# A change to a kernel

A Trainium2 kernel in raw Bass. Each change is traced through the code before it is run; then its result is given, and at the end why.

## The inputs

The reference program's inputs, by name, type and shape:

~~~text
r_dense_x: float32 [512, 128]
ids: int32 [512, 26]
tbl_0: float32 [1250, 128]
tbl_1: float32 [12500, 128]
tbl_2: float32 [1250, 128]
tbl_3: float32 [1000, 128]
tbl_4: float32 [1250, 128]
tbl_5: float32 [1250, 128]
tbl_6: float32 [125000, 128]
tbl_7: float32 [12500, 128]
tbl_8: float32 [1250, 128]
tbl_9: float32 [1000, 128]
tbl_10: float32 [1000, 128]
tbl_11: float32 [1250, 128]
tbl_12: float32 [1000, 128]
tbl_13: float32 [12500, 128]
tbl_14: float32 [12500, 128]
tbl_15: float32 [12500, 128]
tbl_16: float32 [12500, 128]
tbl_17: float32 [1250, 128]
tbl_18: float32 [12500, 128]
tbl_19: float32 [12500, 128]
tbl_20: float32 [1250, 128]
tbl_21: float32 [1250, 128]
tbl_22: float32 [1000, 128]
tbl_23: float32 [1250, 128]
tbl_24: float32 [1250, 128]
tbl_25: float32 [1000, 128]
W_top1: float32 [479, 512]
b_top1: float32 [512]
W_top2: float32 [512, 256]
b_top2: float32 [256]
W_top3: float32 [256, 1]
~~~

## The kernel

This version passes the check below.

~~~python
from contextlib import ExitStack
import concourse.bass as bass
from concourse import mybir
F32 = mybir.dt.float32
F32R = mybir.dt.float32r
I32 = mybir.dt.int32
ALU = mybir.AluOpType
ACT = mybir.ActivationFunctionType
P = 128
TILES = 4
BATCH = TILES * P
FIELDS = 26
SLOTS = FIELDS + 1
D = 128
VOCAB = [1250, 12500, 1250, 1000, 1250, 1250, 125000, 12500, 1250, 1000, 1000, 1250, 1000,
         12500, 12500, 12500, 12500, 1250, 12500, 12500, 1250, 1250, 1000, 1250, 1250, 1000]
EARLY_FIELDS = [3, 9, 10, 12, 22, 25]
LATE_FIELDS = [0, 2, 4, 5, 8, 11]
ONEHOT_FIELDS = EARLY_FIELDS + LATE_FIELDS
GATHER_FIELDS = [f for f in range(FIELDS) if f not in ONEHOT_FIELDS]
SLOT_FIELDS = EARLY_FIELDS + [FIELDS] + LATE_FIELDS + GATHER_FIELDS
NE = len(EARLY_FIELDS)
NL = len(LATE_FIELDS)
NO = len(ONEHOT_FIELDS)
NG = len(GATHER_FIELDS)
DENSE = NE
KNOWN = NO + 1
COUPLES = -(-NO // 2)
EARLY_COUPLES = NE // 2
CHUNKS = [-(-VOCAB[ONEHOT_FIELDS[2 * c]] // 125) for c in range(COUPLES)]
FIELDS_OF = [min(2, NO - 2 * c) for c in range(COUPLES)]
CHUNK0 = [sum(CHUNKS[:c]) for c in range(COUPLES + 1)]
MAX_CHUNKS = max(CHUNKS)
assert all(VOCAB[f] <= P * CHUNKS[i // 2] for i, f in enumerate(ONEHOT_FIELDS))
HELD = 5
WIDE = 3
HELD_TILES = 2
RING = 7
AHEAD = 3
SPREAD = 2
ACT_ROWS = {1: [7], 2: [7], 3: [9], 4: [9]}
FIRST_GROUPS = [range(0, 4), range(4, 6)]
GROUPS = [range(0, 4), range(4, 8), range(8, 12), range(12, 14)]
NGROUPS = len(GROUPS)
NFIRST = len(FIRST_GROUPS)
assert FIRST_GROUPS[-1].stop == NL and GROUPS[-1].stop == NG
JQ = P // 4
PARTS = 4
GRAM_AFTER = [1, 3, 5, 7]
QB = JQ // 2
H1 = 512
H2 = 256
N1 = H1 // P
N2 = H2 // P
N1_DVE = N1 // 2
WARM = [1, 1, 1, 2]
PACKS = [
    (16, 0, [(1, 0, 8), (0, 1, 16)]),
    (8, 0, [(1, 0, 8), (0, 1, 8)]),
    (24, 0, [(1, 0, 3), (0, 1, 24)]),
    (4, 0, [(8, 8, 3), (1, 0, 4), (0, 1, 4)]),
    (2, 0, [(4, 4, 6), (1, 0, 2), (0, 1, 2)]),
    (1, 0, [(2, 2, 13)]),
    (26, 24, [(0, 1, 2)]),
]
PACKED_AFTER = {0: 0, 2: 1, 6: 2}
def pack_order():
    order = []
    for g0, f0, dims in PACKS:
        box = [(f0, g0)]
        for step_g, step_f, count in dims:
            box = [(f + n * step_f, g + n * step_g) for f, g in box for n in range(count)]
        order += box
    return order
PAIRS = SLOTS * (SLOTS - 1) // 2
assert sorted(pack_order()) == [(f, g) for f in range(SLOTS) for g in range(f + 1, SLOTS)]
PAIR_CHUNKS = -(-PAIRS // P)
def by_act(c, k):
    return k in ACT_ROWS.get(c, [])
def rows_made(c, k, act):
    return sum(by_act(a, b) == act for a in range(c + 1) for b in range(CHUNKS[a] if a < c else k + 1))
def row_place(t, i):
    return NL + t % HELD_TILES * NG + i
def slot(i):
    return i if i < NE else i + 1
def build(nc, ids_gather, ids_onehot, xt, tabs, tables, w1, w2, small, out):
    with ExitStack() as ctx:
        def sb(name, shape, dt=F32):
            return ctx.enter_context(nc.sbuf_tensor(name, shape, dt))
        def sem(name):
            return ctx.enter_context(nc.semaphore(name))
        ident = sb("ident", [P, P])
        pick = sb("pick", [2 * SPREAD, 2 * SPREAD], F32R)
        row_ids = sb("row_ids", [P, 2, MAX_CHUNKS])
        ids_rows = sb("ids_rows", [P, NL + TILES * NG], I32)
        row_ids_neg = sb("row_ids_neg", [P, 2, MAX_CHUNKS])
        ids_flat = sb("ids_flat", [2 * SPREAD, BATCH], F32R)
        ids_wide = sb("ids_wide", [P, WIDE, 2, BATCH])
        table = sb("table", [P, HELD, MAX_CHUNKS, D])
        high = sb("high", [P, 2, 2, MAX_CHUNKS, D], F32R)
        low = sb("low", [P, 2, 2, MAX_CHUNKS, D], F32R)
        onehot = sb("onehot", [P, RING, 2, BATCH], F32R)
        rows = sb("rows", [P, NL + HELD_TILES * NG, D])
        zeros = sb("zeros", [P, 2 * P])
        known = sb("known", [P, KNOWN, BATCH])
        vecs = sb("vecs", [P, 2, P, SLOTS])
        dots = sb("dots", [P, SLOTS, 32])
        pairs = sb("pairs", [P, PAIR_CHUNKS * P])
        pairs_t = sb("pairs_t", [P, PAIR_CHUNKS, P])
        w1_sb = sb("w1_sb", [P, PAIR_CHUNKS + 1, H1])
        w2_sb = sb("w2_sb", [P, N1, H2])
        small_sb = sb("small_sb", [P, N1 + 2 * N2])
        h1 = sb("h1", [P, N1, P])
        h2 = sb("h2", [P, N2, P])
        y = sb("y", [1, BATCH])
        ids_in = w2_sb[0:2 * SPREAD, 0:2, :].rearrange("p n m -> p (n m)").bitcast(I32)
        b1_sb = small_sb[:, 0:N1]
        b2_sb = small_sb[:, N1:N1 + N2]
        w3_sb = small_sb[:, N1 + N2:]
        turn_ps = ctx.enter_context(nc.psum_tensor("turn_ps", [P, 2, 512], F32))
        look_ps = ctx.enter_context(nc.psum_tensor("look_ps", [P, 2, 512], F32))
        gram_ps = ctx.enter_context(nc.psum_tensor("gram_ps", [P, 2, 512], F32))
        mlp_ps = ctx.enter_context(nc.psum_tensor("mlp_ps", [P, 2, 512], F32))
        ids_first_landed, ids_rest_landed, ids_in_landed = sem("ids_first_landed"), sem("ids_rest_landed"), sem("ids_in_landed")
        x_landed = sem("x_landed")
        table_landed = [sem(f"table_landed{i}") for i in range(NO)]
        wx_landed, w1_landed, w2_landed, small_landed = sem("wx_landed"), sem("w1_landed"), sem("w2_landed"), sem("small_landed")
        first_landed = [sem(f"first_landed{u}") for u in range(NFIRST)]
        rows_landed = [sem(f"rows_landed{u}") for u in range(NGROUPS)]
        blank = sem("blank")
        zeros_ready = sem("zeros_ready")
        consts_ready = sem("consts_ready")
        pick_ready = sem("pick_ready")
        flat_ready = sem("flat_ready")
        wide_made = sem("wide_made")
        wide_landed = [sem(f"wide_landed{c}") for c in range(SPREAD, COUPLES)]
        neg_ready = sem("neg_ready")
        dist_ready = sem("dist_ready")
        wide_ready = sem("wide_ready")
        high_ready = sem("high_ready")
        low_ready = sem("low_ready")
        onehot_ready = [sem("onehot_ready_dve"), sem("onehot_ready_act")]
        chunk_done = sem("chunk_done")
        look_saved = sem("look_saved")
        turned = sem("turned")
        turn_saved = sem("turn_saved")
        known_placed = sem("known_placed")
        wide_int = ids_wide[:].bitcast(I32)
        gram_done = sem("gram_done")
        dots_ready = sem("dots_ready")
        pairs_packed = sem("pairs_packed")
        pairs_turned = sem("pairs_turned")
        pairs_saved = [sem(f"pairs_saved{c}") for c in range(PAIR_CHUNKS)]
        h1_done = sem("h1_done")
        h1_saved = [sem("h1_saved_dve"), sem("h1_saved_act")]
        h2_done = sem("h2_done")
        h2_saved = [sem(f"h2_saved{m}") for m in range(N2)]
        y_done = sem("y_done")
        y_saved = sem("y_saved")
        out_landed = sem("out_landed")
        h_cols = [slice(n * P, (n + 1) * P) for n in range(4)]
        def wide_of(c):
            return (ids_wide if c < SPREAD else wide_int)[:, c % WIDE, 0:FIELDS_OF[c], samples(c)]
        def samples(c):
            return slice(0 if c < EARLY_COUPLES else P, BATCH)
        def look_banks(c):
            return mlp_ps if c % 2 == 0 else look_ps
        def pairs_bank(c):
            return gram_ps[:, c, 0:P] if c < 2 else look_ps[:, 1, 0:P]
        def high_of(i):
            return high[:, (i // 2) % 2, i % 2, 0:CHUNKS[i // 2], :]
        def low_of(i):
            return low[:, (i // 2) % 2, i % 2, 0:CHUNKS[i // 2], :]
        def table_of(i):
            return table[:, i % HELD, 0:CHUNKS[i // 2], :]
        def table_dma(eng, i):
            eng.dma_start(table_of(i).rearrange("p k d -> p (k d)"), tabs[i]).then_inc(table_landed[i], 16)
        block = ctx.enter_context(nc.Block())
        @block.sync
        def _(sp):
            sp.dma_start(ids_rows[:, 0:NL + NG], ids_gather[:, 0:NL + NG]).then_inc(ids_first_landed, 16)
            table_dma(sp, 0)
            sp.dma_start(ids_rows[:, NL + NG:], ids_gather[:, NL + NG:]).then_inc(ids_rest_landed, 16)
            table_dma(sp, 2)
            table_dma(sp, 3)
            table_dma(sp, 4)
            sp.dma_start(known[:, DENSE, :], xt).then_inc(x_landed, 16)
            def wide_dma(c):
                if c >= WIDE:
                    sp.wait_ge(onehot_ready[0], rows_made(c - WIDE, CHUNKS[c - WIDE] - 1, False))
                    sp.wait_ge(onehot_ready[1], rows_made(c - WIDE, CHUNKS[c - WIDE] - 1, True))
                n = FIELDS_OF[c] * BATCH
                sp.dma_start(wide_int[:, c % WIDE, 0:FIELDS_OF[c], :].rearrange("p f b -> p (f b)"),
                             ids_onehot[2 * c * BATCH:2 * c * BATCH + n].rearrange("(o n) -> o n", o=1)
                             .to_broadcast([P, n])).then_inc(wide_landed[c - SPREAD], 16)
            wide_dma(2)
            for i in range(HELD, NO):
                sp.wait_ge(low_ready, i - HELD + 1)
                table_dma(sp, i)
                if i in (6, 8, 10):
                    wide_dma(i // 2)
                if i == 7:
                    sp.dma_start(w1_sb[:, PAIR_CHUNKS, :], w1[:, PAIR_CHUNKS * H1:]).then_inc(wx_landed, 16)
            sp.dma_start(small_sb[:], small).then_inc(small_landed, 16)
            sp.dma_start(w1_sb[:, 0:PAIR_CHUNKS, :].rearrange("p c n -> p (c n)"), w1[:, 0:PAIR_CHUNKS * H1]
                         ).then_inc(w1_landed, 16)
            sp.dma_start(w2_sb[:].rearrange("p n m -> p (n m)"), w2).then_inc(w2_landed, 16)
            sp.wait_ge(y_saved, TILES)
            sp.dma_start(out.rearrange("b o -> o b"), y[:]).then_inc(out_landed, 16)
            sp.wait_ge(out_landed, 16)
        @block.gpsimd
        def _(pool):
            nc.gpsimd.memset(ident[:], 0.0).then_inc(blank, 1)
            pool.wait_ge(blank, 1)
            nc.gpsimd.affine_select(out=ident[:], in_=ident[:], compare_op=ALU.not_equal, fill=1.0, base=0,
                                    pattern=[[-1, P]], channel_multiplier=1).then_inc(consts_ready, 1)
            for i, n in enumerate((8, 10)):
                nc.gpsimd.iota(row_ids[:, i, 0:n], pattern=[[1, n]], base=0, channel_multiplier=n,
                               allow_small_or_imprecise_dtypes=True).then_inc(consts_ready, 1)
            for i, n in enumerate((8, 10)):
                nc.gpsimd.iota(row_ids_neg[:, i, 0:n], pattern=[[-1, n]], base=0, channel_multiplier=-n,
                               allow_small_or_imprecise_dtypes=True).then_inc(neg_ready, 1)
            def gather(field, at, place, landed):
                nc.gpsimd.indirect_dma_start(rows[:, place, :], None, tables[field],
                                             bass.IndirectOffsetOnAxis(ap=ids_rows[:, at:at + 1], axis=0)
                                             ).then_inc(landed, 16)
            pool.wait_ge(ids_first_landed, 16)
            for u in range(NFIRST):
                for i in FIRST_GROUPS[u]:
                    gather(LATE_FIELDS[i], i, i, first_landed[u])
            for t in range(TILES):
                if t == 1:
                    pool.wait_ge(ids_rest_landed, 16)
                for u in range(NGROUPS):
                    if t > 0:
                        pool.wait_ge(rows_landed[u], t * 16 * len(GROUPS[u]))
                    if t >= HELD_TILES:
                        pool.wait_ge(turned, NFIRST + (t - HELD_TILES) * NGROUPS + u + 1)
                    for i in GROUPS[u]:
                        gather(GATHER_FIELDS[i], NL + t * NG + i, row_place(t, i), rows_landed[u])
        @block.tensor
        def _(pe):
            def widen(c):
                if c >= 1:
                    pe.wait_ge(wide_ready, c)
                for f in range(2):
                    mm = nc.tensor.matmul(gram_ps[:, f, :], pick[:, 2 * c + f:2 * c + f + 1].to_broadcast([2 * SPREAD, P]),
                                          ids_flat[:], start=True, stop=True)
                mm.then_inc(wide_made, 1)
            def product(c, f, k, part, start, stop):
                return nc.tensor.matmul(look_banks(c)[:, f, samples(c)], part(2 * c + f)[:, k, :],
                                        onehot[:, (CHUNK0[c] + k) % RING, f, samples(c)], start=start, stop=stop)
            def row_made(c, k):
                if by_act(c, k):
                    pe.wait_ge(onehot_ready[1], rows_made(c, k, True))
                else:
                    pe.wait_ge(onehot_ready[0], rows_made(c, k, False))
            def look_up(c, between={}):
                n = CHUNKS[c]
                if c >= 2:
                    pe.wait_ge(look_saved, c - 1)
                for k in range(AHEAD):
                    row_made(c, k)
                    for f in range(FIELDS_OF[c]):
                        pe.wait_ge(high_ready, 2 * c + f + 1)
                        product(c, f, k, high_of, k == 0, False)
                for k in range(n):
                    if k + AHEAD < n:
                        row_made(c, k + AHEAD)
                        for f in range(FIELDS_OF[c]):
                            product(c, f, k + AHEAD, high_of, False, False)
                    for f in range(FIELDS_OF[c]):
                        pe.wait_ge(low_ready, 2 * c + f + 1)
                        mm = product(c, f, k, low_of, False, k == n - 1)
                    mm.then_inc(chunk_done, 1)
                    for step in between.get(k, ()):
                        step()
            def turn_first(u):
                if u >= 2:
                    pe.wait_ge(turn_saved, u - 1)
                pe.wait_ge(first_landed[u], 16 * len(FIRST_GROUPS[u]))
                for n, i in enumerate(FIRST_GROUPS[u]):
                    mm = nc.tensor.transpose(turn_ps[:, u % 2, n * P:(n + 1) * P], rows[:, i, :], ident[:])
                mm.then_inc(turned, 1)
            def turn(t, u):
                pe.wait_ge(turn_saved, t * NGROUPS + (NFIRST + u - 1))
                pe.wait_ge(rows_landed[u], t * (16 * len(GROUPS[u])) + 16 * len(GROUPS[u]))
                for n, i in enumerate(GROUPS[u]):
                    mm = nc.tensor.transpose(turn_ps[:, (NFIRST + u) % 2, n * P:(n + 1) * P],
                                             rows_at(t, i), ident[:])
                mm.then_inc(turned, 1)
            def rows_at(t, i):
                return rows[:, row_place(t, i), :]
            def warm(n):
                for _ in range(n):
                    nc.tensor.matmul(turn_ps[:, 0, 0:2 * P], zeros[:, 0:P], zeros[:], start=True, stop=True)
            def dense(t):
                if t == 0:
                    pe.wait_ge(look_saved, COUPLES - 1)
                    pe.wait_ge(x_landed, 16)
                    pe.wait_ge(wx_landed, 16)
                for n in range(N1):
                    nc.tensor.matmul(mlp_ps[:, n // N1_DVE, h_cols[n % N1_DVE]], w1_sb[:, PAIR_CHUNKS, n * P:(n + 1) * P],
                                     known[:, DENSE, bass.ts(t, P)], start=(n % N1_DVE == 0), stop=False,
                                     skip_group_check=True)
            def gram(t, part):
                pe.wait_ge(known_placed, t + 1)
                pe.wait_ge(turn_saved, t * NGROUPS + (NFIRST + NGROUPS))
                for bq in range(part * JQ // PARTS, (part + 1) * JQ // PARTS):
                    for j in range(4):
                        v = vecs[:, t % 2, j * JQ + bq, :]
                        q = bq % QB
                        mm = nc.tensor.matmul(gram_ps[32 * j:32 * j + SLOTS, bq // QB, q * SLOTS:(q + 1) * SLOTS],
                                              v, v, start=True, stop=True)
                if part == PARTS - 1:
                    mm.then_inc(gram_done, 1)
            def turn_pairs(t):
                for c in range(PAIR_CHUNKS):
                    if t == 0 and c == 2:
                        pe.wait_ge(look_saved, COUPLES)
                    pe.wait_ge(pairs_packed, t * PAIR_CHUNKS + (c + 1))
                    nc.tensor.transpose(pairs_bank(c), pairs[:, c * P:(c + 1) * P], ident[:]).then_inc(pairs_turned, 1)
            def layer1(t, sums):
                for c, n in sums:
                    pe.wait_ge(pairs_saved[c], t + 1)
                    mm = nc.tensor.matmul(mlp_ps[:, n // N1_DVE, h_cols[n % N1_DVE]], w1_sb[:, c, n * P:(n + 1) * P],
                                          pairs_t[:, c, :], start=False, stop=(c == PAIR_CHUNKS - 1),
                                          skip_group_check=True)
                    if c == PAIR_CHUNKS - 1 and n % N1_DVE == N1_DVE - 1:
                        mm.then_inc(h1_done, 1)
            def layer2(t, ns):
                for n in ns:
                    pe.wait_ge(h1_saved[n // N1_DVE], t * N1_DVE + n % N1_DVE + 1)
                    for m in range(N2):
                        mm = nc.tensor.matmul(look_ps[:, m, 0:P], w2_sb[:, n, m * P:(m + 1) * P],
                                              h1[:, n, :], start=(n == 0), stop=(n == N1 - 1))
                        if n == N1 - 1:
                            mm.then_inc(h2_done, 1)
            def layer3(t):
                for m in range(N2):
                    pe.wait_ge(h2_saved[m], t + 1)
                    mm = nc.tensor.matmul(look_ps[0:1, 0, P:2 * P], w3_sb[:, m:m + 1], h2[:, m, :],
                                          start=(m == 0), stop=(m == N2 - 1))
                mm.then_inc(y_done, 1)
            pe.wait_ge(zeros_ready, 1)
            warm(WARM[0])
            pe.wait_ge(pick_ready, 1)
            pe.wait_ge(flat_ready, 1)
            widen(0)
            warm(WARM[1])
            widen(1)
            warm(WARM[2])
            look_up(0)
            turn_first(0)
            look_up(1)
            turn_first(1)
            turn(0, 0)
            look_up(2)
            turn(0, 1)
            look_up(3)
            turn(0, 2)
            look_up(4)
            turn(0, 3)
            between = {k: [lambda part=part: gram(0, part)] for part, k in enumerate(GRAM_AFTER)}
            between[0] = [lambda: turn(1, 0)]
            between[2] = [lambda: turn(1, 1)]
            between[4] = [lambda: dense(0)]
            look_up(5, between)
            pe.wait_ge(w1_landed, 16)
            pe.wait_ge(w2_landed, 16)
            pe.wait_ge(small_landed, 16)
            sums = [(c, n) for c in range(PAIR_CHUNKS) for n in range(N1)]
            for t in range(TILES):
                last = t == TILES - 1
                if t > 0:
                    dense(t)
                if not last:
                    turn(t + 1, 2)
                if t + 2 < TILES:
                    turn(t + 1, 3)
                if t > 0:
                    layer3(t - 1)
                if last:
                    warm(WARM[3])
                turn_pairs(t)
                if last:
                    layer1(t, sums)
                    layer2(t, range(N1))
                    layer3(t)
                elif t + 2 == TILES:
                    layer1(t, sums[:6])
                    turn(t + 1, 3)
                    layer1(t, sums[6:8])
                    pe.wait_ge(pairs_saved[2], t + 1)
                    gram(t + 1, 0)
                    layer1(t, sums[8:])
                    gram(t + 1, 1)
                    pe.wait_ge(y_saved, t)
                    layer2(t, range(0, 2))
                    gram(t + 1, 2)
                    layer2(t, range(2, N1))
                    gram(t + 1, 3)
                else:
                    layer1(t, sums[:6])
                    pe.wait_ge(pairs_saved[2], t + 1)
                    gram(t + 1, 0)
                    layer1(t, sums[6:])
                    gram(t + 1, 1)
                    if t > 0:
                        pe.wait_ge(y_saved, t)
                    layer2(t, range(0, 2))
                    turn(t + 2, 0)
                    gram(t + 1, 2)
                    layer2(t, range(2, N1))
                    turn(t + 2, 1)
                    gram(t + 1, 3)
        @block.vector
        def _(dve):
            copy = nc.vector.tensor_copy
            def make_onehot(c, k):
                at = CHUNK0[c] + k
                if at >= RING:
                    dve.wait_ge(chunk_done, at - RING + 1)
                nc.vector.tensor_scalar(onehot[:, at % RING, 0:FIELDS_OF[c], samples(c)], wide_of(c),
                                        row_ids[:, (CHUNKS[c] - 8) // 2, k:k + 1], None, ALU.is_equal
                                        ).then_inc(onehot_ready[0], 1)
            def make_look_up(c):
                if c < SPREAD:
                    dve.wait_ge(wide_ready, c + 1)
                else:
                    dve.wait_ge(wide_landed[c - SPREAD], 16)
                for k in range(AHEAD):
                    make_onehot(c, k)
                for i in range(2 * c, 2 * c + FIELDS_OF[c]):
                    dve.wait_ge(high_ready, i + 1)
                    nc.vector.tensor_tensor(low_of(i), table_of(i), high_of(i).bitcast(F32), ALU.subtract
                                            ).then_inc(low_ready, 1)
                for k in range(AHEAD, CHUNKS[c]):
                    if not by_act(c, k):
                        make_onehot(c, k)
            def pack(t):
                dve.wait_ge(gram_done, t + 1)
                nc.vector.transpose(dots[:], gram_ps[:, :, 0:QB * SLOTS].rearrange("p h (q g) -> p g h q", g=SLOTS)
                                    ).then_inc(dots_ready, 1)
                dve.wait_ge(dots_ready, t + 1)
                at = 0
                for n_pack, (g, f, dims) in enumerate(PACKS):
                    n = 1
                    for _, _, count in dims:
                        n *= count
                    src = bass.AP(tensor=dots[:].tensor, offset=g * 32 + f,
                                  ap=[[SLOTS * 32, P]] + [[32 * step_g + step_f, count]
                                                          for step_g, step_f, count in dims])
                    names = "abc"[:len(dims)]
                    dst = pairs[:, at:at + n]
                    if len(dims) > 1:
                        dst = dst.rearrange(f"p ({' '.join(names)}) -> p {' '.join(names)}",
                                            **{x: d[2] for x, d in zip(names, dims)})
                    ins = copy(dst, src)
                    if n_pack in PACKED_AFTER:
                        ins.then_inc(pairs_packed, 1)
                    at += n
            def save_layer1(t):
                for c in range(PAIR_CHUNKS) if t < TILES - 1 else (2,):
                    dve.wait_ge(pairs_turned, t * PAIR_CHUNKS + (c + 1))
                    copy(pairs_t[:, c, :], pairs_bank(c)).then_inc(pairs_saved[c], 1)
                dve.wait_ge(h1_done, t * 2 + 1)
                for n in range(N1_DVE):
                    nc.vector.tensor_scalar(h1[:, n, :], mlp_ps[:, 0, h_cols[n]], b1_sb[:, n:n + 1],
                                            0.0, ALU.add, ALU.max).then_inc(h1_saved[0], 1)
            nc.vector.memset(zeros[:], 0.0).then_inc(zeros_ready, 1)
            nc.vector.memset(pairs[:, PAIRS:], 0.0)
            dve.wait_ge(consts_ready, 1)
            copy(pick[:], ident[0:2 * SPREAD, 0:2 * SPREAD]).then_inc(pick_ready, 1)
            dve.wait_ge(ids_in_landed, 16)
            copy(ids_flat[:], ids_in).then_inc(flat_ready, 1)
            dve.wait_ge(consts_ready, 3)
            for c in range(COUPLES):
                make_look_up(c)
            dve.wait_ge(small_landed, 16)
            for t in range(TILES):
                pack(t)
                save_layer1(t)
            dve.wait_ge(h2_done, TILES * N2 - 1)
            nc.vector.tensor_scalar(h2[:, 0, :], look_ps[:, 0, 0:P], b2_sb[:, 0:1], 0.0, ALU.add,
                                    ALU.max).then_inc(h2_saved[0], 1)
        @block.scalar
        def _(act):
            copy = nc.scalar.copy
            act.dma_start(ids_in, ids_onehot[0:2 * SPREAD * BATCH].rearrange("(n b) -> n b", b=BATCH)).then_inc(ids_in_landed, 16)
            table_dma(act, 1)
            def save_wide(c):
                act.wait_ge(wide_made, c + 1)
                copy(ids_wide[:, c % WIDE, :, :], gram_ps[:]).then_inc(wide_ready, 1)
            def make_high(i):
                act.wait_ge(table_landed[i], 16)
                if i >= 4:
                    act.wait_ge(chunk_done, CHUNK0[i // 2 - 1])
                copy(high_of(i), table_of(i)).then_inc(high_ready, 1)
            def save_look_up(c):
                act.wait_ge(chunk_done, CHUNK0[c + 1])
                s = slot(2 * c)
                n = FIELDS_OF[c]
                copy(known[:, s:s + n, samples(c)], look_banks(c)[:, 0:n, samples(c)]).then_inc(look_saved, 1)
            def spread(bank, n):
                return bank[:, 0:n * P].rearrange("p (s b) -> p b s", b=P)
            def place(t, slots):
                return copy(vecs[:, t % 2, :, slots], known[:, slots, bass.ts(t, P)].rearrange("p s b -> p b s"))
            def save_first(u):
                act.wait_ge(turned, u + 1)
                g = FIRST_GROUPS[u]
                copy(vecs[:, 0, :, NE + 1 + g.start:NE + 1 + g.stop], spread(turn_ps[:, u % 2, :], len(g))
                     ).then_inc(turn_saved, 1)
            def save_turn(t, u):
                act.wait_ge(turned, NFIRST + t * NGROUPS + u + 1)
                g = GROUPS[u]
                copy(vecs[:, t % 2, :, KNOWN + g.start:KNOWN + g.stop], spread(turn_ps[:, (NFIRST + u) % 2, :], len(g))
                     ).then_inc(turn_saved, 1)
            def save_h2(t, m):
                act.wait_ge(h2_done, t * N2 + m + 1)
                nc.scalar.activation(h2[:, m, :], look_ps[:, m, 0:P], ACT.Relu,
                                     bias=b2_sb[:, m:m + 1]).then_inc(h2_saved[m], 1)
            def save_y(t):
                act.wait_ge(y_done, t + 1)
                copy(y[:, bass.ts(t, P)], look_ps[0:1, 0, P:2 * P]).then_inc(y_saved, 1)
            def make_rows(c):
                if c < SPREAD:
                    act.wait_ge(wide_ready, SPREAD)
                else:
                    act.wait_ge(wide_landed[c - SPREAD], 16)
                n = samples(c).stop - samples(c).start
                if c < COUPLES - 1:
                    dist = gram_ps[:, :, samples(c)]
                else:
                    dist = dots[:].rearrange("p g q -> p (g q)")[:, 0:2 * n].rearrange("p (f b) -> p f b", f=2)
                for k in ACT_ROWS[c]:
                    at = CHUNK0[c] + k
                    if rows_made(c, k, True) > 1:
                        act.wait_ge(onehot_ready[1], rows_made(c, k, True) - 1)
                    nc.scalar.activation(dist, wide_of(c), ACT.Abs,
                                         bias=row_ids_neg[:, (CHUNKS[c] - 8) // 2, k:k + 1]).then_inc(dist_ready, 1)
                    act.wait_ge(dist_ready, rows_made(c, k, True))
                    if at >= RING:
                        act.wait_ge(chunk_done, at - RING + 1)
                    nc.scalar.activation(onehot[:, at % RING, :, samples(c)], dist, ACT.Relu,
                                         bias=1.0, scale=-1.0).then_inc(onehot_ready[1], 1)
            def save_last_layer1():
                t = TILES - 1
                for c in range(2):
                    act.wait_ge(pairs_turned, t * PAIR_CHUNKS + (c + 1))
                    copy(pairs_t[:, c, :], pairs_bank(c)).then_inc(pairs_saved[c], 1)
            def save_h1(t):
                act.wait_ge(h1_done, t * 2 + 2)
                for n in range(N1_DVE, N1):
                    nc.scalar.activation(h1[:, n, :], mlp_ps[:, 1, h_cols[n % N1_DVE]], ACT.Relu,
                                         bias=b1_sb[:, n:n + 1]).then_inc(h1_saved[1], 1)
            save_wide(0)
            make_high(0)
            make_high(1)
            save_wide(1)
            act.wait_ge(neg_ready, 2)
            make_high(2)
            make_high(3)
            save_look_up(0)
            make_rows(1)
            make_high(4)
            make_high(5)
            save_first(0)
            save_look_up(1)
            make_rows(2)
            make_high(6)
            make_high(7)
            save_first(1)
            save_turn(0, 0)
            save_look_up(2)
            make_rows(3)
            make_high(8)
            make_high(9)
            save_turn(0, 1)
            save_look_up(3)
            make_rows(4)
            make_high(10)
            make_high(11)
            save_turn(0, 2)
            act.wait_ge(x_landed, 16)
            act.wait_ge(look_saved, EARLY_COUPLES)
            place(0, slice(0, NE + 1)).then_inc(known_placed, 1)
            save_look_up(4)
            save_turn(0, 3)
            save_turn(1, 0)
            save_turn(1, 1)
            place(1, slice(0, NE + 1))
            save_look_up(5)
            act.wait_ge(look_saved, COUPLES)
            place(1, slice(NE + 1, KNOWN)).then_inc(known_placed, 1)
            act.wait_ge(small_landed, 16)
            for t in range(TILES):
                if t < TILES - 1:
                    save_turn(t + 1, 2)
                    if t > 0:
                        save_y(t - 1)
                    save_turn(t + 1, 3)
                else:
                    save_y(t - 1)
                    save_last_layer1()
                if t + 2 < TILES:
                    act.wait_ge(gram_done, t + 1)
                    place(t + 2, slice(0, KNOWN)).then_inc(known_placed, 1)
                save_h1(t)
                if t + 2 < TILES:
                    save_turn(t + 2, 0)
                    save_turn(t + 2, 1)
                if t < TILES - 1:
                    save_h2(t, 0)
                save_h2(t, 1)
            save_y(TILES - 1)
def kernel(**inputs):
    import numpy as np
    import concourse.bacc as bacc
    from concourse.bass_utils import run_bass_kernel_spmd
    row_of = {}
    for i in range(SLOTS):
        for j in range(i + 1, SLOTS):
            row_of[i, j] = len(row_of)
    order = [row_of[tuple(sorted((SLOT_FIELDS[f], SLOT_FIELDS[g])))] for f, g in pack_order()]
    w1_in = np.asarray(inputs["W_top1"])
    w1 = np.zeros(((PAIR_CHUNKS + 1) * P, H1), w1_in.dtype)
    w1[:PAIRS] = w1_in[np.array(order)]
    w1[PAIR_CHUNKS * P:] = w1_in[PAIRS:]
    ids = np.asarray(inputs["ids"])
    by_tile = ids.reshape(TILES, P, FIELDS)
    small = np.concatenate([np.asarray(inputs["b_top1"]).reshape(N1, P).T,
                            np.asarray(inputs["b_top2"]).reshape(N2, P).T,
                            np.asarray(inputs["W_top3"]).reshape(N2, P).T], axis=1)
    arrays = {
        "ids_gather": np.concatenate([by_tile[0][:, LATE_FIELDS]] + [by_tile[t][:, GATHER_FIELDS] for t in range(TILES)],
                                     axis=1),
        "ids_onehot": ids[:, ONEHOT_FIELDS].T.reshape(-1),
        "xt": np.asarray(inputs["r_dense_x"]).T,
        "w1": w1.reshape(PAIR_CHUNKS + 1, P, H1).transpose(1, 0, 2).reshape(P, -1),
        "w2": np.asarray(inputs["W_top2"]).reshape(N1, P, H2).transpose(1, 0, 2).reshape(P, -1),
        "small": small,
    }
    for i, f in enumerate(ONEHOT_FIELDS):
        tab = np.zeros((P * CHUNKS[i // 2], D), np.float32)
        tab[:VOCAB[f]] = inputs[f"tbl_{f}"]
        arrays[f"tab_{i}"] = tab.reshape(P, -1)
    for f in LATE_FIELDS + GATHER_FIELDS:
        arrays[f"tbl_{f}"] = inputs[f"tbl_{f}"]
    nc = bacc.Bacc("TRN2", target_bir_lowering=False, num_devices=1)
    given, dram = {}, {}
    for name, a in arrays.items():
        given[f"{name}_dram"] = np.ascontiguousarray(a)
        dram[name] = nc.dram_tensor(f"{name}_dram", given[f"{name}_dram"].shape,
                                    mybir.dt.from_np(given[f"{name}_dram"].dtype), kind="ExternalInput").ap()
    out = nc.dram_tensor("out_dram", (BATCH, 1), F32, kind="ExternalOutput").ap()
    build(nc, dram["ids_gather"], dram["ids_onehot"], dram["xt"], [dram[f"tab_{i}"] for i in range(NO)],
          {f: dram[f"tbl_{f}"] for f in LATE_FIELDS + GATHER_FIELDS}, dram["w1"], dram["w2"], dram["small"], out)
    result = run_bass_kernel_spmd(nc, [given], core_ids=[0])
    return result.results[0]["out_dram"]
~~~

## The check

Each version is built for the chip and then run in the instruction-level simulator with its race detector on. The run must end, and the outputs must be finite and agree with the reference within bounds. A version can fail by a data race, a semaphore race, a deadlock, NaN or inf, wrong values, a read of memory that it has not written, or a refusal by the build. The simulator fills memory that was never written with NaN and refuses most reads of bytes that still belong to an earlier tile. The race detector takes semaphore waits and drains, with what follows from them, as order. Queue order serves between TensorE's matmuls and transposes, except in the row-tile case below; on another engine it does not order a compute instruction's write after an earlier compute instruction's read, whatever the distance. It also counts as data races, when nothing orders them, two engines on one PSUM bank and 32-partition quadrant, reads included; two matmuls from different row tiles of one tiling mode into one bank and quadrant; and two Pool instructions in which different Q7 cores both read or both write the same 16 partitions, the cores being counted from each operand's start partition. A wait on an engine's compute instruction covers its earlier compute instructions. Most reads of SBUF or PSUM bytes last written under another tensor's name are refused, padding included.

## Change 1, to the kernel above

~~~diff
--- before.py
+++ after.py
@@ -53,7 +53,7 @@
 N1 = H1 // P
 N2 = H2 // P
 N1_DVE = N1 // 2
-WARM = [1, 1, 1, 2]
+WARM = [1, 1, 1]
 PACKS = [
     (16, 0, [(1, 0, 8), (0, 1, 16)]),
     (8, 0, [(1, 0, 8), (0, 1, 8)]),
@@ -318,6 +318,8 @@
                 for c in range(PAIR_CHUNKS):
                     if t == 0 and c == 2:
                         pe.wait_ge(look_saved, COUPLES)
+                    if t == TILES - 1 and c == 2:
+                        pe.wait_ge(h2_saved[1], t)
                     pe.wait_ge(pairs_packed, t * PAIR_CHUNKS + (c + 1))
                     nc.tensor.transpose(pairs_bank(c), pairs[:, c * P:(c + 1) * P], ident[:]).then_inc(pairs_turned, 1)
             def layer1(t, sums):
@@ -378,13 +380,13 @@
                     turn(t + 1, 2)
                 if t + 2 < TILES:
                     turn(t + 1, 3)
-                if t > 0:
+                if t > 0 and not last:
                     layer3(t - 1)
-                if last:
-                    warm(WARM[3])
                 turn_pairs(t)
                 if last:
                     layer1(t, sums)
+                    layer3(t - 1)
+                    pe.wait_ge(y_saved, t)
                     layer2(t, range(N1))
                     layer3(t)
                 elif t + 2 == TILES:
@@ -601,8 +603,8 @@
                         save_y(t - 1)
                     save_turn(t + 1, 3)
                 else:
+                    save_last_layer1()
                     save_y(t - 1)
-                    save_last_layer1()
                 if t + 2 < TILES:
                     act.wait_ge(gram_done, t + 1)
                     place(t + 2, slice(0, KNOWN)).then_inc(known_placed, 1)
~~~

### Trace

1. Hunks in order.
   - `WARM` loses its fourth entry.
   - `turn_pairs` gains `pe.wait_ge(h2_saved[1], t)` at t=3, c=2, before the transpose into `look_ps[:, 1, 0:P]`.
   - In the PE loop at t=3, `layer3(2)` and `warm(WARM[3])` leave the place before `turn_pairs(3)`. `layer3(t - 1)` and `pe.wait_ge(y_saved, t)` now sit between `layer1` and `layer2`.
   - On ACT at t=3, `save_last_layer1()` now precedes `save_y(2)`.

2. Does anything still index `WARM[3]`? The remaining calls are `warm(WARM[0])`, `[1]` and `[2]`, so the list is long enough. The removed matmuls wrote `turn_ps[:, 0, 0:2 * P]`, carried no semaphore, and nothing reads that bank after `save_turn(3, 3)`. Their removal loses no data.

3. Which waits moved with `layer3(2)`? It held `h2_saved[0] >= 3` and `h2_saved[1] >= 3`, both formerly ahead of `turn_pairs(3)`.
   - c=0 and c=1 write `gram_ps` banks 0 and 1. Their guards are `pairs_packed >= 10` and `>= 11`, which follow DVE's transpose of `gram_ps` in `pack(3)`.
   - c=2 writes `look_ps` bank 1, last read by ACT in `save_h2(2, 1)`. That instruction makes the third increment of `h2_saved[1]`, and the new wait asks for 3. The PSUM rule that two engines must not share a bank and quadrant is met here.
   - ACT's `save_h2(2, 0)` reads bank 0, and the c=2 transpose does not touch it.

4. Is the value 3 exact? `h2_saved[1]` is incremented only by ACT, at t=0,1,2,3. The fourth increment needs `h2_done >= 8`, which comes from `layer2(3)`, later on PE. At the wait, 3 can only mean t=2.

5. Deadlock check at t=3.
   - ACT first waits `pairs_turned >= 10` and 11. PE gives these after `pairs_packed`, without needing anything later from ACT. The c=2 wait is met by ACT's t=2 iteration.
   - DVE copies c=2 at `pairs_turned >= 12`. `layer1(3)` waits `pairs_saved[c] >= 4`, with c=0,1 from ACT and c=2 from DVE.
   - PE then runs `layer3(2)`, and `y_done` becomes 3. ACT's `save_y(2)` waits exactly 3 and raises `y_saved` to 3, which releases PE's `y_saved >= 3`.
   - Only then does ACT do `save_h1(3)`, with `h1_done >= 8` already produced. `layer2(3)` gets `h1_saved[1]` 7 and 8 from it. The old ACT order would have stalled against this PE order; the swap matches it.

6. Does `layer3(2)` collide in `look_ps` bank 0? Its output is `look_ps[0:1, 0, P:2 * P]`. `save_h2(2, 0)` has finished by its own `h2_saved[0] >= 3`, and `save_y(1)` by the `y_saved >= 2` wait in the t=2 branch. DVE at this time may read `mlp_ps` bank 0 for h1, a different bank. Nothing touches bank 0 beside it.

7. Does `layer2(3)` overrun the saved y or the pair chunk? Bank 0 is next written after `y_saved >= 3`, so ACT's read is complete. Bank 1 was read by DVE for `pairs_t[:, 2, :]`, and `layer1(3)` waited `pairs_saved[2] >= 4`. The `start=True` of `layer3(2)` clears bits of bank 0, but no `layer2(3)` group is open yet, and the latter begins with its own `start=(n == 0)`. No partial sum is lost.

8. Is h2 of tile 2 still intact when `layer3(2)` reads it later? Its next writers are DVE at `h2_done >= 7` and ACT at `h2_done >= 8`. Both increments come from `layer2(3)`, behind `layer3(2)` on PE, whose matmuls complete in program order. The reads are covered.

9. Could `h2_saved[0]` be met by mixed increments? ACT makes 1 to 3 and DVE makes the fourth. DVE's needs `h2_done >= 7`, hence PE past its wait for 3. For `pairs_saved[0]`, ACT's fourth follows `pairs_turned >= 10`, after PE consumed 3. Both have a single possible set of increments.

10. ACT's early writes of `pairs_t[:, 0:2, :]` follow `pairs_turned` at t=3, which PE issues after all of `layer1(2)`. `dense(3)` opens `mlp_ps`, untouched by the moved `layer3`. The final `layer3(3)` waits `h2_saved` 4 on both, and SP waits `y_saved >= 4`.

11. The riskiest new access is the c=2 transpose into `look_ps` bank 1 without the earlier `layer3(2)`. `pe.wait_ge(h2_saved[1], t)` closes it, and `pe.wait_ge(y_saved, t)` closes the bank 0 reuse. No fault was found; a pass is expected.

Verdict before the run: it passes the check (chance of passing: 95 in 100).

### Result

The version passed the check.

## Why change 1 passed

A near version failed with a data race:

~~~text
PsumBankConflict: PSUM bank conflict (core 0): PE WRITE(look_ps) and the earlier Activation READ(look_ps) both use PSUM bank 3, partitions 0-31, and nothing orders them: the earlier instruction is Activation instruction #67 and engine PE is only synchronized with Activation instructions through #65.
Prior Instruction I-1947 : ACT Activation wait:S[h2_done]>=6 out=[dt.float32@h2_set+128:[[256, 128], [1, 128]]] in=[dt.float32@look_ps_set+512:[[1024, 128], [1, 128]], dt.float32@small_sb_set+5:[[8, 128], [1, 1]], 1, 0] func=ActivationFunctionType.Relu  update:S[h2_saved1]++1
[cut]
~~~

From that version to this one:

~~~diff
--- before.py
+++ after.py
@@ -319,4 +319,6 @@
                     if t == 0 and c == 2:
                         pe.wait_ge(look_saved, COUPLES)
+                    if t == TILES - 1 and c == 2:
+                        pe.wait_ge(h2_saved[1], t)
                     pe.wait_ge(pairs_packed, t * PAIR_CHUNKS + (c + 1))
                     nc.tensor.transpose(pairs_bank(c), pairs[:, c * P:(c + 1) * P], ident[:]).then_inc(pairs_turned, 1)
~~~

The fragile place is `look_ps` bank 1 at t=3. ACT's `save_h2(2, 1)` reads `look_ps[:, 1, 0:P]`, and the c=2 transpose of `turn_pairs(3)` writes the same columns through `pairs_bank(2)`. In the kernel before the change, `layer3(2)` ran ahead of `turn_pairs(3)`, and its `pe.wait_ge(h2_saved[m], t + 1)` with m=1 made PE wait for that read. Moving `layer3(2)` behind `layer1(3)` took that order away. `pe.wait_ge(h2_saved[1], t)` at t=3, c=2 puts it back: the third increment of `h2_saved[1]` is the one attached to `save_h2(2, 1)`.

The near version lacks only these two lines. Its message names an Activation Relu with `wait:S[h2_done]>=6`, input `look_ps_set+512` and update `S[h2_saved1]++1`, which is `save_h2(2, 1)`, against a PE write in bank 3, partitions 0-31. The PE instruction is cut. After that read PE writes the bank only in the c=2 transpose and in `layer2(3)`, and `layer2(3)` stands behind the `h2_saved[1]` wait of `layer3(2)`, so it is the c=2 transpose.

The deciding rule, from the PSUM page and the message, is that two engines on one bank and quadrant need an order. On bank 0, `pe.wait_ge(y_saved, t)` before `layer2(3)` covers `save_y(2)`, and ACT's swapped order lets that wait be met.

On a chip. No chip run of this version is shown, and a pass in the simulator leaves that open.

The trace in hindsight. The forecast was right. Step 3 decided it, by following the waits that left with `layer3(2)` to the c=2 transpose and matching the new wait to the third increment of `h2_saved[1]`; step 4 showed that the value 3 has one meaning. The pass settles the deadlock doubt of step 5 and the bank 0 doubts of steps 6 and 7 for the simulator.

To carry over. When a matmul group moves later on TensorE, list the semaphore waits that go with it and check each PSUM write it used to precede for a reader on another engine that those waits covered.
